# A change to a kernel

A Trainium2 kernel in Tile. Each change is traced through the code before it is run; then its result is given, and at the end why.

## The inputs

From the reference program:

~~~python
kernel_name = 'mk_gnn_preln_d1_gnn_r8_bad59f'
def setup_inputs(seed: int=0):
    np.random.seed(seed)
    _w = jnp.asarray
    def _rec_inputs():
        import jax
        import jax.numpy as jnp
        _gk = jax.random.key(seed)
        x = -0.0003713 + 1 * jax.random.normal(jax.random.fold_in(_gk, 1), (12500, 256), jnp.float32)
        src = jax.random.randint(jax.random.fold_in(_gk, 2), (200000,), 0, 12500, jnp.int32)
        dst = jnp.minimum((12500 * jax.random.uniform(jax.random.fold_in(_gk, 3), (200000,)) ** 2.0).astype(jnp.int32), 99999)
        _o = jnp.argsort(dst, stable=True)
        src = src[_o]
        dst = dst[_o]
        return (x, src, dst)
    x, src, dst = _rec_inputs()
    def _L0_gnn_setup():
        import jax, jax.numpy as jnp
        import numpy as np
        N, HID, HEADS = (6250, 256, 8)
        D = HID // HEADS
        E = 100000
        def _gnn_layer(x, edge_index, Wq, bq, Wk, bk, Wv, bv, Wskip, bskip, gamma, beta):
            n = x.shape[0]
            src, dst = (edge_index[0], edge_index[1])
            q = (x @ Wq + bq).reshape(n, HEADS, D)
            k = (x @ Wk + bk).reshape(n, HEADS, D)
            v = (x @ Wv + bv).reshape(n, HEADS, D)
            logits = jnp.einsum('ehd,ehd->eh', q[dst], k[src]) / jnp.sqrt(jnp.float32(D))
            seg_max = jax.ops.segment_max(logits, dst, num_segments=n)
            expv = jnp.exp(logits - seg_max[dst])
            denom = jax.ops.segment_sum(expv, dst, num_segments=n)
            attn = expv / denom[dst]
            agg = jax.ops.segment_sum(attn[:, :, None] * v[src], dst, num_segments=n)
            out = agg.reshape(n, HID) + (x @ Wskip + bskip)
            h = jax.nn.gelu(out, approximate=False)
            y = x + h
            mu = jnp.mean(y, axis=-1, keepdims=True)
            var = jnp.var(y, axis=-1, keepdims=True)
            return (y - mu) / jnp.sqrt(var + 1e-05) * gamma + beta
        key = jax.random.key(seed)
        ks = jax.random.split(key, 12)
        s = 0.02
        x = jax.random.normal(ks[0], (N, HID), dtype=jnp.float32)
        edge_index = jax.random.randint(ks[1], (2, E), 0, N, dtype=jnp.int64)
        Wq = jax.random.normal(ks[2], (HID, HID), dtype=jnp.float32) * s
        bq = jnp.zeros((HID,), dtype=jnp.float32)
        Wk = jax.random.normal(ks[3], (HID, HID), dtype=jnp.float32) * s
        bk = jnp.zeros((HID,), dtype=jnp.float32)
        Wv = jax.random.normal(ks[4], (HID, HID), dtype=jnp.float32) * s
        bv = jnp.zeros((HID,), dtype=jnp.float32)
        Wskip = jax.random.normal(ks[5], (HID, HID), dtype=jnp.float32) * s
        bskip = jnp.zeros((HID,), dtype=jnp.float32)
        gamma = jnp.ones((HID,), dtype=jnp.float32)
        beta = jnp.zeros((HID,), dtype=jnp.float32)
        return {'x': x, 'edge_index': edge_index, 'Wq': Wq, 'bq': bq, 'Wk': Wk, 'bk': bk, 'Wv': Wv, 'bv': bv, 'Wskip': Wskip, 'bskip': bskip, 'gamma': gamma, 'beta': beta}
    _L0_gnn_all = _L0_gnn_setup()
    _L0_gnn_in = {k: v for k, v in _L0_gnn_all.items() if k in ('Wq', 'bq', 'Wk', 'bk', 'Wv', 'bv', 'Wskip', 'bskip', 'gamma', 'beta')}
    del _L0_gnn_all
    return {'x': x, 'src': src, 'dst': dst, 'L0_gnn_Wq': _L0_gnn_in['Wq'], 'L0_gnn_bq': _L0_gnn_in['bq'], 'L0_gnn_Wk': _L0_gnn_in['Wk'], 'L0_gnn_bk': _L0_gnn_in['bk'], 'L0_gnn_Wv': _L0_gnn_in['Wv'], 'L0_gnn_bv': _L0_gnn_in['bv'], 'L0_gnn_Wskip': _L0_gnn_in['Wskip'], 'L0_gnn_bskip': _L0_gnn_in['bskip'], 'L0_gnn_gamma': _L0_gnn_in['gamma'], 'L0_gnn_beta': _L0_gnn_in['beta']}
~~~

## The kernel

This version passes the check below. Parts that the changes do not touch are left out, as marked.

~~~python
import bisect
import math
from contextlib import ExitStack
import concourse.bass as bass
import concourse.tile as tile
from concourse import mybir
from concourse._compat import with_exitstack
# ... lines 8 to 13 stand in the diff
AF = mybir.ActivationFunctionType
OP = mybir.AluOpType
AX = mybir.AxisListType
SP = mybir.EngineType.SP
ACT = mybir.EngineType.Activation
PE = mybir.EngineType.PE
DVE = mybir.EngineType.DVE
# ... lines 21 to 23 left out
P = 128
HEADS = 8
BIG = 1.0e38
OFF = 1 << 20
EPS = 1e-5
S = 8
K = 3
CH = K * P
WN = 64
NARROW = {0: 0, 2: 32, 1: 64, 3: 96}
WNN = 32
USED = {WNN: 30, WN: 60}
FIN_FIRST, WALKED = 15, 47
HALF = P // 2
SURE = 51
DENSE = 16
SKIP = 6128
FIRST = 72
RUNS = (16, 7, 6, 5, 5, 4, 4, 4, 4, 3, 3, 3, 3, 3, 3, 3)
ROUNDS = ((0, 4), (4, 8), (8, 12), (12, 16))
# ... lines 44 to 49 stand in the diff
NOWHERE = 96.0
IN_RANGE = "every node's number in the tables made on the chip is clamped to the list of nodes"
@with_exitstack
def gnn_kernel(ctx: ExitStack, tc: tile.TileContext, x, src, dst, Wq, bq, Wk, bk, Wv, bv,
               Wskip, bskip, gamma, beta, out):
    nc = tc.nc
    N, HID = x.shape
    E = src.shape[0]
# ... lines 58 to 60 left out
    KV = 2 * HID
    NBLK = N // P + 1
# ... lines 63 to 66 left out
    consts = ctx.enter_context(tc.tile_pool(name="consts", bufs=1))
    h_tab = dram.tile([NP + WN, HID], F32, name="h_tab")
    kv_tab = dram.tile([NP, KV], F32, name="kv_tab")
    ident = consts.tile([P, P], F32, name="ident")
    make_identity(nc, ident)
# ... lines 72 to 86 left out
    def pieces(b3, b, scale):
        with tc.tile_pool(name="pcs", bufs=1) as pool:
# ... lines 89 to 94 left out
            nc.gpsimd.tensor_scalar(left[:, 0, :], b, scale, None, op0=OP.mult)
# ... lines 96 to 112 left out
    def transposed(pool, psum, h):
        ps = psum.tile([P, KC, P], F32, name="ps_t")
        for c in range(KC):
            nc.tensor.transpose(ps[:, c, :], h[:, c * P:(c + 1) * P], ident)
        hT = pool.tile([P, KC, P], F32, name="hT")
        return hT, nc.scalar.copy(hT, ps)
# ... lines 119 to 128 left out
    def project(plan, check):
# ... lines 130 to 135 left out
        def aside(zero, biases):
# ... lines 137 to 141 left out
            for i, (b3, scale) in enumerate(((b_q3, qscale), (b_s3, 1.0), (b_o3, 1.0))):
                yield from pieces(b3, biases[:, i, :], scale)
# ... lines 144 to 148 left out
        with tc.tile_pool(name="proj_c", bufs=1) as cpool, \
                tc.tile_pool(name="proj", bufs=2) as pool, \
                tc.tile_pool(name="proj_ps", bufs=2, space=PSUM) as psum:
# ... lines 152 to 188 left out
            def normalise(i):
# ... lines 190 to 194 left out
                nc.scalar.activation(h_of[g][:, b, :], x_in[g][:, b, :], AF.Relu,
                                     scale=nr[:, b, 1:2], bias=nr[:, b, 0:1])
# ... lines 197 to 201 left out
            def turn(i):
                ps = psum.tile([P, KC, P], F32, name="ps_t")
                h = h_of[group[i]][:, i - starts[group[i]], :]
                for c in range(KC):
                    nc.tensor.transpose(ps[:, c, :], h[:, c * P:(c + 1) * P], ident)
                hT = pool.tile([P, KC, P], F32, name="hT", bufs=4)
                nc.scalar.copy(hT, ps)
# ... lines 209 to 214 left out
            zero = cpool.tile([WN, HID], F32, name="zero")
# ... lines 216 to 223 left out
            for _ in range(WARM):
                nc.tensor.transpose(warm[:, 0, :], ident, ident)
            measured = summed = counted = scaled = normalised = ahead = 0
            rooted, waiting, full, ends = [], [], [], [a + n for a, n in zip(starts, sizes)]
            filler, rest = aside(zero, biases), 0
# ... lines 229 to 257 left out
            rest = next(plan)
            for i in range(NBLK):
# ... lines 260 to 283 left out
                hT = turned.pop(i)
# ... lines 285 to 315 left out
                if rest < 0:
                    rest += 1
                    next(check, None)
                else:
                    rest -= 1
                if rest == 0:
                    rest = next(plan, NBLK)
# ... lines 323 to 327 left out
    def queries(q_tab):
        with tc.tile_pool(name="qry", bufs=2) as pool, \
                tc.tile_pool(name="qry_ps", bufs=2, space=PSUM) as psum:
            for b in range(NBLK):
# ... lines 332 to 340 left out
                nc.scalar.copy(q, ps)
                nc.sync.dma_start(q_tab[b * P:(b + 1) * P, :], q)
    def finish(pool, psum, n, xt, sums, weights, h, b_s, bet, o):
# ... lines 344 to 362 left out
        for b in range(n):
            nc.scalar.activation(o[:, b, :], o[:, b, :], AF.Identity, scale=rstd[:, b:b + 1],
# ... lines 365 to 369 left out
    NST = next(n for n in range(K, P)
               if S * ((n - 1) * (CH - 1) + KL * P - 1) >= E - SKIP + ROOM)
    HOLDS = (NST - 1) * (CH - 1) + KL * P - 1
# ... lines 373 to 381 left out
    near = pl.tile([6 * S, S * WN], BF16, name="near")
    near_n = pl.tile([6 * S, 4 * WNN + 4 * WN], BF16, name="near_n")
    e_tab = dram.tile([NST, 6 * S, CH], BF16, name="e_tab")
    pen_tab = dram.tile([NST, 2, S, CH + 1], BF16, name="pen_tab")
    run_tab = dram.tile([P, SIDE * sum(RUNS) + P], F32, name="run_tab")
    cnt_tab = dram.tile([P, NBLK, DENSE], I16, name="cnt_tab")
    with tc.tile_pool(name="pln", bufs=1) as pool, tc.tile_pool(name="pln_e", bufs=1) as ep, \
            tc.tile_pool(name="pln_ps", bufs=1, space=PSUM) as psum:
        with tc.manual_schedule():
            project(*make_plan(tc, pool, ep, psum, src, dst, N, HOLDS, NST, NT, dram, ident,
# ... lines 392 to 394 left out
    with tc.If(fits > 0) as branch:
        table = dram.tile([S, NT, SUMS], F32, name="table")
        walk_streams(tc, N, HID, NST, KL, many, ident, idx, d0_row, slot_row, near, near_n, e_tab, pen_tab,
                     h_tab, kv_tab, table, x, out, w_q, w_s, one_row, b_q3, b_s3, b_o3,
                     gam, beta, eps, run_tab, cnt_tab, own, Wk, bk, Wv, bv)
    with branch.Else():
# ... lines 401 to 403 left out
        walk_partitions(tc, src, dst, N, NP, HID, ident, flag, q_tab, kv_tab, gtab, dram)
        with tc.tile_pool(name="gfin", bufs=2) as pool, \
                tc.tile_pool(name="gfin_c", bufs=1) as cpool, \
                tc.tile_pool(name="gfin_ps", bufs=2, space=PSUM) as psum:
# ... lines 408 to 438 left out
def fetch_edges(nc, t, a, E, C):
    full, rest = divmod(E, C)
# ... lines 441 to 443 left out
    if rest:
        nc.gpsimd.dma_start(t[full:full + 1, :rest], a[full * C:].rearrange("(p c) -> p c", p=1))
# ... lines 446 to 457 left out
def make_plan(tc, pool, ep, psum, src, dst, N, HOLDS, NST, NT, dram, ident, flag, idx, d0_row,
              slot_row, e_tab, pen_tab, run_tab, own):
    nc = tc.nc
    E = src.shape[0]
    D = P * own.shape[1] // HEADS
    STEP = CH - 1
    SPARE = S * HOLDS - (E - SKIP)
    NR = sum(RUNS)
    C = -(-max(E, SKIP + (S - 1) * HOLDS + STEP * NST + 1) // P)
# ... lines 467 to 483 left out
    ones = pool.tile([P, CH], BF16, name="row_ones")
# ... lines 485 to 499 left out
    step = pool.tile([NST, 1], F32, name="step")
    nc.gpsimd.iota(step, pattern=[[0, 1]], base=0, channel_multiplier=STEP,
                   allow_small_or_imprecise_dtypes=True)
    slot = pool.tile([NST, CH], F32, name="slot_n")
    nc.gpsimd.iota(slot, pattern=[[1, CH]], base=0, channel_multiplier=0,
# ... lines 505 to 518 left out
    sch = pool.tile([NST + 2, S, CH], I32, name="sch", tag="sch")
    nc.gpsimd.memset(sch[NST:], 0)
    d = ep.tile([P, C + 1], F32, name="chk_d")
    def check():
        nc.scalar.copy(d[:, C:], nxt_i)
        for a in range(0, C, C // 3):
            nc.scalar.copy(d[:, a:min(C, a + C // 3)], dst_i[:, a:min(C, a + C // 3)])
# ... lines 526 to 532 left out
    def plan():
# ... lines 534 to 551 left out
        less = pool.tile([P, DENSE + 1, FIRST], BF16, name="less", tag="dch")
        part = pool.tile([P, DENSE + 1], BF16, name="part")
# ... lines 554 to 582 left out
        ps = psum.tile([P, DENSE + 1], F32, name="ps_w")
# ... lines 584 to 596 left out
        at = pool.tile([NST, S], F32, name="at_f")
# ... lines 598 to 725 left out
        def tables():
# ... lines 727 to 729 left out
            pen = pool.tile([NST, S, CH + 1], BF16, name="pen", tag="sch")
            nc.vector.memset(pen[:, :, 0:1], -BIG)
            nc.vector.memset(pen[:, :, CH:], -BIG)
            for s in range(S):
                nc.vector.tensor_tensor(pen[:, s, 1:CH], u[:, s, 1:], u[:, s, :CH - 1],
# ... lines 735 to 740 left out
            yield from each(pen[:, :, 1:CH], pen[:, :, 1:CH], AF.Identity, BIG, low_pen)
# ... lines 742 to 750 left out
            one = row(1)
            for s in range(S):
                nc.vector.tensor_tensor(one[:, s], sf[:, s], nought[:, s], op=OP.subtract)
                if s % 2:
                    yield 1
            stored(1, one)
            for r in (3, 4):
                stored(r, ones[:NST, None, :].to_broadcast([NST, S, CH]))
# ... lines 759 to 763 left out
        sf_wide = pool.tile([NST + 2, S, CH], F32, name="sf", tag="dch")
        sf = sf_wide[:NST]
        for s in range(S + 4):
            if s < S:
                nc.scalar.copy(sf_wide[:, s], sch[:, s])
            if s >= 4:
                ps = psum.tile([P, K, NST + 2], F32, name="ps_i")
                for j in range(K):
                    nc.tensor.transpose(ps[:, j, :], sf_wide[:, s - 4, j * P:(j + 1) * P],
                                        ident[:NST + 2, :NST + 2])
# ... lines 774 to 778 left out
        line = pool.tile([1, 3, S], F32, name="line")
# ... lines 780 to 796 left out
        for i, w in enumerate((WNN, WN)):
# ... lines 798 to 810 left out
        F = NST * S
# ... lines 812 to 829 left out
        nc.vector.tensor_scalar(full, done, float(P), None, op0=OP.is_ge)
# ... lines 831 to 842 left out
        one = pool.tile([1, F], F32, name="one", tag="ge_t")
        nc.vector.memset(one, 1.0)
        gvu = ep.tile([1, 3, F], F32, name="gvu", tag="hd")
        yield from spend(1)
        nc.vector.tensor_tensor_scan(gvu[:, 0], one, more_b, 0.0, op0=OP.mult, op1=OP.add)
# ... lines 848 to 868 left out
        ps = psum.tile([2, P], F32, name="ps_w")
        nc.tensor.transpose(ps, worst, ident)
# ... lines 871 to 874 left out
        nc.tensor.transpose(ps1, both, ident[:2, :2])
# ... lines 876 to 907 left out
        ps = psum.tile([1, 3, P], F32, name="ps_w")
        for i in range(3):
            nc.tensor.transpose(ps[:, i, :], k[:, 5 + i:6 + i], ident)
# ... lines 911 to 926 left out
def make_near(tc, near, near_n):
    nc = tc.nc
    wide = S * WN
    with tc.tile_pool(name="near", bufs=1) as pool:
# ... lines 931 to 944 left out
        for out, cols in ((near, wide), (near_n, near_n.shape[1])):
            shape = [6 * S, cols]
            n = pool.tile(shape, F32, name="near_m")
            if cols == wide:
                iota(n, [[0, S], [1, WN]])
                for s, at in NARROW.items():
                    lo = s * WN + at % WN
                    rest = s * WN + (at + WNN) % WN
                    iota(n[:, lo:lo + WNN], [[1, WNN]])
                    nc.gpsimd.memset(n[:, rest:rest + WNN], NOWHERE)
            else:
                iota(n[:, :P], [[0, 4], [1, WNN]], -1)
                iota(n[:, P:], [[0, 4], [1, WN]], -1)
# ... lines 958 to 968 left out
            if cols == wide:
                iota(grp, [[1, S], [0, WN]])
            else:
                for s, at in NARROW.items():
                    iota(grp[:, at:at + WNN], [[0, WNN]], s)
                iota(grp[:, P:], [[1, 4], [0, WN]], 4)
# ... lines 975 to 985 left out
            if cols < wide:
                ends = pool.tile([6 * S, 1], F32, name="near_e")
                nc.gpsimd.tensor_sub(ends, pick[:, 3:4], pick[:, 5:6])
                for a, w in ((0, WNN), (P, WN)):
                    first = slice(a, a + 4 * w, w)
# ... lines 991 to 993 left out
def walk_streams(tc, N, HID, NST, KL, many, ident, idx, d0_row, slot_row, near, near_n, e_tab, pen_tab, h_tab,
# ... lines 995 to 997 left out
    KV = kv_tab.shape[1]
# ... lines 999 to 1005 left out
    NB2 = (h_tab.shape[0] - WN) // (2 * P)
    NR = sum(RUNS)
# ... lines 1008 to 1013 left out
    def keep(ins):
        before = latest.get(ins.ins.engine)
        if before is not None:
            behind(ins, before)
        latest[ins.ins.engine] = ins.ins.name
        return ins
# ... lines 1020 to 1026 left out
    class Pair:
# ... lines 1028 to 1069 left out
        def turn(self):
            ps = self.ps_h()
            for b in range(2):
                for c in range(KC):
                    self.keep(nc.tensor.transpose(ps[:, b, c, :], self.h[:, b, c * P:(c + 1) * P],
                                                  ident))
            self.hT = self.pool.tile([P, 2, KC, P], F32, name="hT", bufs=1)
            self.keep(nc.scalar.copy(self.hT, ps))
# ... lines 1078 to 1082 left out
        def skip(self, part=None):
            if not part:
                self.ps = self.ps_o()
                self.keep(nc.tensor.matmul(self.ps, one_row, twice(b_s3), start=True, stop=False,
                                           skip_group_check=True))
            for b in range(2) if part is None else (part,):
                for c in range(KC):
                    self.keep(nc.tensor.matmul(self.ps[:, b, :], self.hT[:, b, c, :], w_s[:, c, :],
                                               start=False, stop=False, skip_group_check=True))
        def add(self):
            for b in range(2):
                self.keep(nc.tensor.matmul(self.ps[:, b, :], ident, self.o[:, b, :], start=False,
                                           stop=True, skip_group_check=True))
# ... lines 1096 to 1115 left out
        def normal(self):
            for b in range(2):
                self.keep(nc.scalar.activation(self.g[:, b, :], self.g[:, b, :], AF.Identity,
                                               scale=self.rstd[:, b:b + 1],
# ... lines 1120 to 1136 left out
        def shifted(self):
            self.xb = hot_ps.tile([P, 2, HID], F32, name="ps_hot")
            self.keep(nc.tensor.matmul(self.xb, one_row, twice(b_o3), start=True, stop=False,
                                       skip_group_check=True))
            for b in range(2):
                self.keep(nc.tensor.matmul(self.xb[:, b, :], ident, self.x[:, b, :], start=False,
                                           stop=True, skip_group_check=True))
        def scale(self, first=nc.vector, then=nc.vector):
# ... lines 1145 to 1162 left out
    class Half(Pair):
# ... lines 1164 to 1197 left out
        def store(self, part, queue=nc.sync):
            self.put(self.rows_of(out, self.nodes[part]), self.parts(self.y)[part], queue)
    rest = []
    with ExitStack() as es:
        def pool_of(name, bufs, **kw):
            return es.enter_context(tc.tile_pool(name=name, bufs=bufs, **kw))
        one = pool_of("wk1", 1)
        gath = pool_of("gath", 6)
        early = pool_of("early", 3)
        hold = pool_of("hold", 2)
        hot = pool_of("hot", 2)
        work = pool_of("work", 2)
        fin = pool_of("fin", 2)
        qe_ps = pool_of("qe_ps", 2, space=PSUM)
        hot_ps = pool_of("hot_ps", 2, space=PSUM)
        xt_ps = pool_of("xt_ps", 1, space=PSUM)
        ag_ps = pool_of("ag_ps", 1, space=PSUM)
        ones = one.tile([P, 1], F32, name="ones")
# ... lines 1216 to 1221 stand in the diff
        low = one.tile([P, P], BF16, name="low")
        less_b = one.tile([P, 1], F32, name="less_b")
        nc.vector.memset(pin, BIG)
        wden = []
        for i in range(2):
            t = one.tile([P, S, HEADS], F32, name=f"wden{i}")
# ... lines 1228 to 1231 left out
        dummy = one.tile([1, 2], F32, name="dummy")
# ... lines 1233 to 1237 left out
        step = [dict() for _ in range(NST + 3)]
        def where(s):
            return (0, NARROW[s], WNN) if s in NARROW else (s // 2 - 1, s % 2 * WN, WN)
        def prefetch(c):
            g = step[c]
            g["et"] = early.tile([6 * S, CH], BF16, name="et")
            keep(nc.sync.dma_start(g["et"], e_tab[c]))
        def penalties(c):
            g = step[c]
            g["pen"] = early.tile([P, CH + 1], BF16, name="pen", bufs=2)
            keep(nc.sync.dma_start(g["pen"], bass.AP(
                tensor=pen_tab.tensor, offset=pen_tab.offset + c * 2 * S * (CH + 1),
                ap=[[CH + 1, 2 * S], [0, HEADS], [1, CH + 1]])))
        def windows(c):
            hw = step[c]["hw"] = hold.tile([P, 3, HID], F32, name="hw")
# ... lines 1253 to 1261 left out
        def turn_windows(c, part):
            g = step[c]
            tiles = (range(1), range(1, 3))[part]
            ps = hot_ps.tile([P, 2, KC, P], F32, name="ps_hot")[:, :len(tiles)]
            for r, i in enumerate(tiles):
                for k in range(KC):
                    keep(nc.tensor.transpose(ps[:, :, k, r::2] if part else ps[:, 0, k, :],
                                             g["hw"][:, i, k * P:(k + 1) * P], ident))
            turns(latest[PE], (1, 2)[part])
            g["hwT"] = hold.tile([P, 2, KC, P], F32, name="hwT", bufs=1)[:, :len(tiles)]
# ... lines 1272 to 1281 stand in the diff
            for b in range(n):
                for k in range(KC):
# ... lines 1284 to 1290 stand in the diff
                ins = nc.gpsimd.indirect_dma_start(
                    out=t[:, s, :], out_offset=None, in_=kv_tab[:, :],
                    in_offset=bass.IndirectOffsetOnAxis(ap=idx[:, s, j, c:c + 1], axis=0))
                if s == 0 and behind:
                    tc.add_manual_dep(ins.ins, behind, mybir.DependencyInfo(
                        mybir.DependencyClass.Sync, mybir.DependencyReason.DATA),
                        reason="turn of the gathers")
            step[c].setdefault("kv", []).append(t)
        waiting = []
# ... lines 1300 to 1306 left out
        def turns(behind, n=1):
            for _ in range(n):
                if waiting:
                    gather_row(*waiting.pop(0), behind)
        def gather_next(c, j):
            if c + 2 < NST and j < tiles_of(c + 2):
                t = gath.tile([P, S, KV], F32, name="kv")
                step[c + 2].setdefault("kv", []).append(t)
# ... lines 1315 to 1321 stand in the diff
            turns(latest[PE], (1, 0, 0, 2)[i])
            keep(nc.scalar.activation(step[c]["to_e"][:, i, :], ps[:, :CH], AF.Relu, scale=-1.0,
                                      bias=ones))
        def hot_n(c, j):
            n = near_n.shape[1]
            if j == 0:
                step[c]["to_n"] = (hot.tile([P, K, n], F32, name="to_n", bufs=1) if c < NST - 1
                                   else done[0].spare(n)[:, None, :])
            ps = hot_ps.tile([P, S * WN], F32, name="ps_hot")[:, :n]
            keep(nc.tensor.matmul(ps, step[c]["et"][:, j * P:(j + 1) * P], near_n, start=True,
                                  stop=True))
            turns(latest[PE], (1, 0, 1)[j])
            keep(nc.scalar.activation(step[c]["to_n"][:, j, :], ps, AF.Relu, scale=-1.0,
                                      bias=ones))
        def spread(c, j, half):
# ... lines 1337 to 1347 stand in the diff
            g = step[c]
            assert all(row[1:3] != (c, j) for row in waiting)
            k = g["kv"][j][:, 4 * half:4 * half + 4, :HID].rearrange("p (a b) d -> p a b d", a=2)
            keep(nc.vector.tensor_tensor(k, g["qe", half].rearrange("p b a d -> p a b d"), k,
                                         op=OP.mult))
        def total(c, j):
# ... lines 1354 to 1364 left out
        def turn(c, j):
# ... lines 1366 to 1370 left out
            keep(nc.tensor.transpose(g["xt"][:SH, j * P:(j + 1) * P], g["L"][:, j, :], ident))
            turns(latest[PE], (2, 2, 1)[j])
            if j == 0:
                keep(nc.scalar.copy(g["xt"][:SH, 0:1],
                                    low0 if c == 0 else step[c - 1]["M"][:, CH - 1:]))
        def maxima(c):
# ... lines 1377 to 1379 left out
            M = g["M"] = work.tile([SH, CH], F32, name="M", bufs=1)[:, :n]
            W = g["W"] = work.tile([SH, CH], F32, name="W", bufs=1)[:, :n]
# ... lines 1382 to 1386 left out
        def turn_back(c):
            g = step[c]
            for j in range(tiles_of(c)):
                keep(nc.tensor.transpose(weight(c, j), g["W"][:, j * P:(j + 1) * P],
                                         ident[:SH, :SH]))
        def products(c):
            step[c]["vw"] = [work.tile([P, S, SUMS], F32, name="vw", bufs=K) for _ in range(K)]
        def weights(c, streams=slice(0, S)):
# ... lines 1395 to 1397 left out
            keep(nc.scalar.copy(wden[c % 2][0:1, streams],
                                g["kv"][0][0:1, streams, HID - HEADS:HID]))
            for j in range(1, tiles_of(c)):
                keep(nc.scalar.copy(g["vw"][j][:, :, :HEADS],
                                    weight(c, j).rearrange("p (s h) -> p s h", s=S)))
        def weigh(c, j, streams=slice(0, S), engine=None):
# ... lines 1404 to 1418 left out
        def add_up(c, i, tiles=range(K)):
            g = step[c]
            streams = [s for s in range(S) if where(s)[0] == i]
            if tiles[0] == 0 and i == 0 and c > NST - 3:
                g["ps", i] = (bank(2)() if c == NST - 2 else logits)[:, :SUMS]
            elif tiles[0] == 0:
                g["ps", i] = (hot_ps.tile([P, 2 * HID], F32, name="ps_hot")
                              if i == 1 or i == 2 and c > NST - 3 else
                              ag_ps.tile([P, 2 * HID], F32, name="ps_a"))[:, :SUMS]
            ps = g["ps", i]
            for j in tiles:
                for s in streams:
                    _, at, w = where(s)
                    keep(nc.tensor.matmul(ps[at:at + w, :],
                                          g["to_n"][:, j, i * P + at:i * P + at + w],
                                          g["vw"][j][:, s, :], start=j == 0,
                                          stop=j == tiles_of(c) - 1, skip_group_check=True))
            if tiles[-1] < tiles_of(c) - 1:
# ... lines 1437 to 1443 left out
            def kept():
                keep(nc.scalar.copy(g["sums"][:, i, :], ps))
            def carried(s, copy=nc.scalar.copy):
                at = where(s)[1]
                keep(copy(step[c + 1]["kv"][0][0:1, s, HID - HEADS:], ps[at:at + 1, :]))
# ... lines 1449 to 1470 left out
        rest = due[NST]
        extra = [m for m in rest if m >= SURE]
        rest = [m for m in rest if m < SURE]
# ... lines 1474 to 1490 left out
        def counted(tiles):
            cnt = work.tile([P, NB2 * 2, DENSE], I16, name="cnt", tag="sums_w", bufs=1)
            for lo, hi in ROUNDS:
                ps = ag_ps.tile([P, 2 * HID], F32, name="ps_a")[:, :(hi - lo) * 2 * NB2]
                for n in range(lo, hi):
                    first = sum(RUNS[:n])
                    for r in range(first, first + RUNS[n]):
                        t = tiles[r // FOUR]
                        if t is None:
                            yield r // FOUR
                            t = tiles[r // FOUR]
                        keep(nc.tensor.matmul(
                            ps[:, (n - lo) * 2 * NB2:(n - lo + 1) * 2 * NB2],
                            t[:, r % FOUR, :P], t[:, r % FOUR, P:], start=r == first,
                            stop=r == first + RUNS[n] - 1, skip_group_check=True))
                keep(nc.scalar.copy(cnt[:, :, lo:hi].rearrange("p b n -> p n b"),
                                    ps.rearrange("p (n b) -> p n b", n=hi - lo)))
            keep(nc.sync.dma_start(cnt_tab, cnt))
        def dense_keys():
# ... lines 1510 to 1515 left out
            keep(nc.scalar.activation(low, ident, AF.Copy, scale=-BIG))
            yield
            ps = hot_ps.tile([P, KC, DENSE], F32, name="ps_hot")
            for k in range(KC):
                keep(nc.tensor.transpose(ps[:, k, :], h0[:, k * P:(k + 1) * P],
                                         ident[:DENSE, :DENSE]))
            h0T = fin.tile([P, KC, DENSE], F32, name="h0T", tag="h")
            keep(nc.scalar.copy(h0T, ps))
            yield
            ps = hot_ps.tile([P, KC, KC, P], F32, name="ps_hot")
            for j in range(KC):
                for k in range(KC):
                    keep(nc.tensor.transpose(ps[:, j, k, :], wk[:, k, j * P:(j + 1) * P], ident))
            wkT = fin.tile([P, KC, KC, P], F32, name="wkT", tag="hT", bufs=1)
            keep(nc.scalar.copy(wkT, ps))
            yield
            ps = hot_ps.tile([P, KC, DENSE], F32, name="ps_hot")
            for j in range(KC):
                cols = slice(j * P, (j + 1) * P)
                keep(nc.tensor.matmul(ps[:, j, :], b_q3[:, cols], one_row[:, :DENSE], start=True,
                                      stop=False, skip_group_check=True))
                for k in range(KC):
                    keep(nc.tensor.matmul(ps[:, j, :], w_q[:, k, cols], h0T[:, k, :], start=False,
                                          stop=k == KC - 1, skip_group_check=True))
# ... lines 1540 to 1546 left out
            for k in range(KC):
                for j in range(KC):
                    keep(nc.tensor.matmul(ps[:, k, :], wkT[:, j, k, :],
                                          q0[:, j].rearrange("p h n -> p (h n)"), start=j == 0,
                                          stop=j == KC - 1, skip_group_check=True))
            for j in range(KC):
                keep(nc.tensor.matmul(ps[:, KC, 0:1], q0[:, j].rearrange("p h n -> p (h n)"),
                                      bk_t[:, j:j + 1], start=j == 0, stop=j == KC - 1,
                                      skip_group_check=True))
            keep(nc.scalar.copy(keys, ps[:, :KC, :]))
            keep(nc.scalar.activation(less_b, ps[:, KC, 0:1], AF.Identity, scale=-1.0))
            keep(nc.vector.memset(acc, 0.0))
            yield
        class Dense:
# ... lines 1561 to 1578 left out
            def turn(self):
                ps = hot_ps.tile([P, KC, 2, P], F32, name="ps_hot")
                for k in range(KC):
                    for b in range(2):
                        keep(nc.tensor.transpose(ps[:, k, b, :],
                                                 self.h[:, b, k, :P], ident))
                keep(nc.scalar.copy(self.room[:, 0:4, P:P + 1],
                                    ones[:, None, :].to_broadcast([P, 4, 1])))
                keep(nc.scalar.activation(
                    self.off.rearrange("p b (h n) -> p b h n", h=HEADS),
                    self.cnt[:, :, None, :].to_broadcast([P, 2, HEADS, DENSE]), AF.Relu, scale=-1.0,
                    bias=ones))
                keep(nc.scalar.copy(self.hT, ps.rearrange("p k b n -> p k (b n)")))
            def logits(self):
                ps = hot_ps.tile([P, 2 * P], F32, name="ps_hot")
                for b in range(2):
                    keep(nc.tensor.matmul(
                        ps[:, b * P:(b + 1) * P],
                        self.off[:, b, :], low, start=True, stop=False, skip_group_check=True))
                for k in range(KC):
                    keep(nc.tensor.matmul(ps, keys[:, k, :], self.hT[:, k, :], start=False,
                                          stop=k == KC - 1, skip_group_check=True))
                keep(nc.scalar.activation(self.p, ps, AF.Identity, scale=-1.0, bias=less_b))
            def top(self):
                keep(nc.vector.tensor_reduce(self.least, self.seen, AX.X, OP.min))
            def exps(self):
                keep(nc.scalar.activation(self.seen, self.seen, AF.Exp, scale=-1.0,
                                          bias=self.least))
            def back(self):
                self.ps = hot_ps.tile([P, 2, P], F32, name="ps_hot")
                for b in range(2):
                    keep(nc.tensor.transpose(self.ps[:, b, :], self.p[:, b * P:(b + 1) * P],
                                             ident))
# ... lines 1612 to 1624 left out
        def dense_rows(c):
# ... lines 1626 to 1633 left out
            for k in range(KC):
                keep(nc.tensor.transpose(ps[:, k, :], acc[:, k, :P], ident))
            keep(nc.tensor.transpose(ps[0:1, KC, :], acc[:, 0, P:], ident))
            keep(nc.scalar.copy(z, ps[:, :KC, :].rearrange("p k n -> p (k n)")))
            keep(nc.scalar.copy(den, ps[0:1, KC, :]))
            yield
            ps = hot_ps.tile([P, SUMS], F32, name="ps_hot")[:DENSE]
            for h in range(HEADS):
                cols, at = slice(HEADS + h * D, HEADS + (h + 1) * D), slice(h * DENSE, (h + 1) * DENSE)
                own_cols = slice(h * D, (h + 1) * D)
                keep(nc.tensor.matmul(ps[:, cols], den[:, at], b_v[:, own_cols], start=True,
                                      stop=False, skip_group_check=True))
                for k in range(KC):
                    keep(nc.tensor.matmul(ps[:, cols], z[:, k * P + h * DENSE:k * P + (h + 1) * DENSE],
                                          wv[:, k, own_cols], start=False, stop=k == KC - 1,
                                          skip_group_check=True))
                keep(nc.tensor.matmul(ps[:, h:h + 1], den[:, at], ones[0:1, :], start=True,
                                      stop=True, skip_group_check=True))
            keep(nc.scalar.copy(row, ps[:, HEADS:]))
            keep(nc.scalar.copy(weight, ps[:, :HEADS]))
# ... lines 1654 to 1669 left out
        tiles = [None] * -(-NR // FOUR)
        counts = counted(tiles)
        def count(upto):
            nonlocal_next = count.next
            while nonlocal_next is not None and nonlocal_next < upto:
                tiles[nonlocal_next] = marks(runs, nonlocal_next)
                nonlocal_next = next(counts, None)
            count.next = nonlocal_next
        count.next = next(counts)
        for i in range(S // 2):
            hot_e(0, i)
        count(4)
# ... lines 1682 to 1687 stand in the diff
            spread(0, 0, half)
        count(12)
# ... lines 1690 to 1695 stand in the diff
        for i in range(S // 2):
            hot_e(1, i)
        gather(1, 0, latest[ACT])
        for j in range(K - 1):
            for half in range(2):
                times(0, j, half)
                spread(0, j + 1, half)
            count(len(tiles) if j else 16)
# ... lines 1704 to 1708 left out
        assert len(rest) == 4
        done, banks = [], {}
        def room(i, parts=2):
            if i % 2 == 0:
                room.tile = gath.tile([P, S, KV], F32, name="kv").rearrange("p s d -> p (s d)")
            half = S * KV // parts
            return room.tile[:, i % 2 * half:i % 2 * half + half]
# ... lines 1716 to 1727 left out
        def places(k, most, engines=(SP,)):
            if not rest:
                return []
            assert rest == list(range(rest[0], rest[0] + len(rest)))
            values = loaded(slot_row[0:1, rest[0]:rest[0] + len(rest), k:k + 2], most, keep, engines)
# ... lines 1733 to 1739 left out
        for c in range(NST - 1):
# ... lines 1741 to 1763 left out
            if c == NST - 2:
                for half in range(2):
                    times(c, K - 1, half)
                    spread(c + 1, 0, half)
# ... lines 1768 to 1790 left out
                if before and c < NST - 2:
                    before.scale()
# ... lines 1793 to 1803 left out
                if c == NST - 2:
                    for half in range(2):
                        times(c + 1, 0, half)
# ... lines 1807 to 1832 left out
            if before:
                before.scale()
# ... lines 1835 to 1891 left out
            spread(c + 1, K - 1, 0)
            queries(c + 2, 0)
            total(c + 1, 1)
            weigh(c, 1)
            gather_next(c, 1)
            if pair:
# ... lines 1898 to 1903 stand in the diff
            turn_windows(c + 2, 1)
            if c + 3 < NST:
                prefetch(c + 3)
            if pair:
                pair.gelu()
            next(ending, None)
            turn(c + 1, 1)
            if pair:
                pair.stats()
            if pair:
                table_of(AF.Sqrt)
                pair.root()
# ... lines 1916 to 1921 stand in the diff
            add_up(c, 0, range(K - 1))
            penalties(c + 2)
            hot_e(c + 2, 3)
            before, pair = pair, pair_next
            if c > 1:
                step[c - 2] = None
        assert not waiting
        assert all(next(e, None) is None for e in (making, ending)) and count.next is None
# ... lines 1930 to 1932 left out
        halves = slice(0, S // 2), slice(S // 2, S)
# ... lines 1934 to 1936 left out
        before.scale(nc.gpsimd, nc.gpsimd)
# ... lines 1938 to 2024 left out
        if extra:
            def held(ins):
                return keep(ins) if ins.ins.engine in (SP, ACT) else ins
            with tc.If(many > 0):
                for n, m in enumerate(extra):
# ... lines 2030 to 2034 left out
                    for stage in (p.turn, p.skip, p.divisors, p.divide, p.add, p.gelu,
                                  p.stats, p.root, p.factors, p.normal, p.shifted, p.scale):
# ... lines 2037 to 2040 left out
        for p in (older, early_two[0], last[0], early_two[1], last[1]):
# ... lines 2042 to 2046 left out
            else:
                p.inverse()
                p.placed()
                for part in range(2 if p is older else 4):
                    p.store(part, nc.sync if p is older else nc.gpsimd)
# ... lines 2052 to 2060 left out
        for p in last:
            p.inverse()
            p.placed()
            for part in range(4):
                p.store(part, nc.sync if p is last[0] or part == 3 else nc.scalar)
def walk_partitions(tc, src, dst, N, NP, HID, ident, flag, q_tab, kv_tab, table, dram):
    nc = tc.nc
    E = src.shape[0]
    KV = kv_tab.shape[1]
# ... lines 2070 to 2072 left out
    T = 8
    C = -(-E // (P * T)) * T
    NCHUNK = C // T
    NBLK = NP // P
# ... lines 2077 to 2083 left out
    with tc.tile_pool(name="zero", bufs=1) as pool:
# ... lines 2085 to 2095 left out
    with tc.If(unsorted > 0):
        sort_edges(tc, src_i, dst_i, sorted_d, ident, NBLK)
    same = edge.tile([P, C], F32, name="same")
    slot = edge.tile([P, C], I32, name="slot")
    label = edge.tile([P, 2], F32, name="label")
    with tc.tile_pool(name="prep", bufs=1) as pool:
# ... lines 2102 to 2139 left out
    for c in range(NCHUNK):
        if c + 2 < NCHUNK:
            gather(c + 2)
        qt, kvt = loaded.pop(c)
        X = small.tile([P, HEADS, T + 1], F32, name="X")
        if c:
            nc.scalar.copy(X[:, :, 0], prev_m[:, :, T])
# ... lines 2147 to 2152 left out
        nc.scalar.activation(
            pen[:, :SC].rearrange("p (h t) -> p h t", h=HEADS)[:, :, 1:],
            same[:, None, c * T:(c + 1) * T].to_broadcast([P, HEADS, T]), AF.Copy,
            scale=BIG, bias=-BIG)
# ... lines 2157 to 2177 left out
        nc.scalar.copy(a4[:, :, :, D], w3)
        nc.scalar.copy(A[:, 1:, SUMS:], M[:, :, 1:].rearrange("p h t -> p t h"))
# ... lines 2180 to 2192 left out
    with tc.tile_pool(name="mrg", bufs=1) as pool, \
            tc.tile_pool(name="mrg_ps", bufs=1, space=PSUM) as psum:
# ... lines 2195 to 2201 left out
        part = (firsts, prev_a[:, T, :])
        labT = pool.tile([P, 2, P], F32, name="labT")
        ps = psum.tile([P, 2, P], F32, name="ps_lab")
        for j in range(2):
            nc.tensor.transpose(ps[:, j, :], label[:, j:j + 1].to_broadcast([P, P]), ident)
# ... lines 2207 to 2214 left out
        for j in range(2):
            mT = psum.tile([P, HEADS, P], F32, name="ps_m")
            for h in range(HEADS):
                nc.tensor.transpose(mT[:, h, :],
                                    part[j][:, SUMS + h:SUMS + h + 1].to_broadcast([P, P]), ident)
# ... lines 2220 to 2225 left out
        for i in range(2):
            nc.vector.tensor_max(fac[:, i], best[:, i, 0], best[:, i, 1])
            nc.vector.tensor_sub(fac[:, i], part[i][:, SUMS:], fac[:, i])
        nc.scalar.activation(fac, fac, AF.Exp)
        for i in range(2):
            nc.vector.tensor_mul(heads(scaled[:, i]), heads(part[i][:, :SUMS]),
                                 fac[:, i, :, None].to_broadcast([P, HEADS, D + 1]))
        tri = pool.tile([P, 2, P], F32, name="tri")
        step = pool.tile([P, P], F32, name="step")
        nc.gpsimd.iota(step, pattern=[[-1, P]], base=0, channel_multiplier=1,
                       allow_small_or_imprecise_dtypes=True)
# ... lines 2237 to 2239 left out
        before = pool.tile([P, 2, P], F32, name="before")
# ... lines 2241 to 2260 left out
def sort_edges(tc, src_i, dst_i, sorted_d, ident, nblk):
    nc = tc.nc
    C = dst_i.shape[1]
    with tc.tile_pool(name="srt", bufs=1) as one, tc.tile_pool(name="srt2", bufs=2) as two, \
            tc.tile_pool(name="srt_ps", bufs=1, space=PSUM) as psum:
        lane = one.tile([P, P], F32, name="lane")
        nc.gpsimd.iota(lane, pattern=[[1, P]], base=0, channel_multiplier=0,
                       allow_small_or_imprecise_dtypes=True)
        step = one.tile([P, P], F32, name="s_step")
        nc.gpsimd.iota(step, pattern=[[1, P]], base=0, channel_multiplier=-1,
                       allow_small_or_imprecise_dtypes=True)
        above = one.tile([P, P], F32, name="above")
        below = one.tile([P, P], F32, name="below")
        nc.vector.tensor_scalar(above, step, 0.0, None, op0=OP.is_gt)
        nc.vector.tensor_scalar(below, step, 0.0, None, op0=OP.is_lt)
        ones = one.tile([P, P], F32, name="ones")
        nc.vector.memset(ones, 1.0)
        part = one.tile([P, C], I32, name="part")
        d = one.tile([P, C], F32, name="s_d")
        lo = one.tile([P, C], F32, name="lo")
        hi = one.tile([P, C], F32, name="hi")
        nc.vector.tensor_copy(d, dst_i)
        nc.vector.tensor_scalar(part, dst_i, P - 1, None, op0=OP.bitwise_and)
        nc.vector.tensor_copy(lo, part)
        nc.vector.tensor_scalar(part, dst_i, P.bit_length() - 1, None, op0=OP.arith_shift_right)
        nc.vector.tensor_copy(hi, part)
        base = one.tile([P, nblk], F32, name="base")
# ... lines 2288 to 2304 left out
        nc.tensor.matmul(ps_a, above, base, start=True, stop=True)
        nc.tensor.matmul(ps_b, ones, base, start=True, stop=True)
        tot = one.tile([P, nblk], F32, name="tot")
        cum = one.tile([P, nblk], F32, name="cum")
# ... lines 2309 to 2312 left out
        with tc.For_i(0, C, 1) as i:
# ... lines 2314 to 2317 left out
            nc.tensor.transpose(ps_t[:, 0, :], hl, ident)
            nc.tensor.transpose(ps_t[:, 1, :], dcol.to_broadcast([P, P]), ident)
            hlT = two.tile([P, P], F32, name="hlT")
            nc.scalar.copy(hlT, ps_t[:, 0, :])
# ... lines 2322 to 2330 left out
            at = two.tile([P, 1], I32, name="at")
# ... lines 2332 to 2339 left out
        both = one.tile([P, C, 2], I32, name="both")
# ... lines 2341 to 2364 left out
~~~

## The check

Each version is built for the chip and then run in the instruction-level simulator with its race detector on. The run must end, and the outputs must be finite and agree with the reference within bounds. A version can fail by a data race, a semaphore race, a deadlock, NaN or inf, wrong values, a read of memory that it has not written, or a refusal by the build. The simulator fills memory that was never written with NaN and refuses most reads of bytes that still belong to an earlier tile. Tile gives a tile its slot at its first write; tiles of one tag take their slots in the order in which the code first writes them, while other ready work may be reordered; a deadlock over slots is found when the kernel is built.

## Change 1, to the kernel above

~~~diff
--- before.py
+++ after.py
@@ -8,6 +8,7 @@
 from concourse.bass import ds
 from concourse.masks import make_identity
 F32 = mybir.dt.float32
+F32R = mybir.dt.float32r
 BF16 = mybir.dt.bfloat16
 I16 = mybir.dt.int16
 I32 = mybir.dt.int32
@@ -44,6 +45,7 @@
 SIDE, FOUR = 2, 4
 ONCE = (2, 51)
 START, WARM = 4, 18
+QBUFS = 2, 2
 LANDED, GATHERED, ASIDE, LATER = 2, 4, 12, 14
 PAD = 127.0
 ROOM = 128
@@ -1216,6 +1218,8 @@
         nc.vector.memset(ones, 1.0)
         low0 = one.tile([SH, 1], F32, name="low0")
         nc.vector.memset(low0, -BIG)
+        less = one.tile([P, P], F32R, name="less")
+        nc.scalar.activation(less, ident, AF.Copy, scale=-1.0)
         pin = one.tile([P, 2 * P + 2], F32, name="pin")
         keys = one.tile([P, KC, P], F32, name="keys")
         acc = one.tile([P, KC, P + 1], F32, name="acc")
@@ -1272,10 +1276,8 @@
             keep(nc.scalar.copy(g["hwT"], ps))
         def queries(c, part):
             g = step[c]
-            if part == 0:
-                g["qw"] = hold.tile([P, 3, HID], F32, name="qw")
-            tiles = (slice(0, 1), slice(1, 3))[part]
-            n = tiles.stop - tiles.start
+            n = part + 1
+            g["qw", part] = hold.tile([P, 2, n, HID], F32R, name=f"qw{part}", bufs=QBUFS[part])
             ps = hot_ps.tile([P, 2, HID], F32, name="ps_hot")[:, :n]
             keep(nc.tensor.matmul(ps, one_row, twice(b_q3, n), start=True, stop=False,
                                   skip_group_check=True))
@@ -1284,7 +1286,14 @@
                     keep(nc.tensor.matmul(ps[:, b, :], g["hwT"][:, b, k, :], w_q[:, k, :],
                                           start=False, stop=k == KC - 1, skip_group_check=True))
             turns(latest[PE], (0, 1)[part])
-            keep(nc.scalar.copy(g["qw"][:, tiles, :], ps))
+            keep(nc.scalar.copy(g["qw", part][:, 0], ps))
+            g["rest"] = ps
+        def remainders(c, part):
+            g = step[c]
+            ps = g.pop("rest")
+            keep(nc.tensor.matmul(ps, less, g["qw", part][:, 0], start=False, stop=True,
+                                  skip_group_check=True))
+            keep(nc.scalar.copy(g["qw", part][:, 1], ps))
         def gather(c, j, behind=None):
             t = gath.tile([P, S, KV], F32, name="kv")
             for s in range(S):
@@ -1315,7 +1324,7 @@
                 waiting.extend((t, c + 2, j, s) for s in range(S))
         def hot_e(c, i):
             if i == 0:
-                step[c]["to_e"] = hot.tile([P, S // 2, CH], F32, name="to_e")
+                step[c]["to_e"] = hot.tile([P, S // 2, CH], F32R, name="to_e")
             ps = hot_ps.tile([P, S * WN], F32, name="ps_hot")
             keep(nc.tensor.matmul(ps[:, :CH], near[:, i * P:(i + 1) * P], step[c]["et"],
                                   start=True, stop=True))
@@ -1337,11 +1346,13 @@
             g = step[c]
             ps = qe_ps.tile([P, 2, 2, HID], F32, name="ps_qe")
             for a in range(2):
-                for b in range(2):
-                    r = slice(b * WN, (b + 1) * WN)
-                    keep(nc.tensor.matmul(ps[:, b, a, :],
-                                          g["to_e"][r, 2 * half + a, j * P:(j + 1) * P],
-                                          g["qw"][r, (half + a) * half, :], start=True, stop=True))
+                for i in range(2):
+                    for b in range(2):
+                        r = slice(b * WN, (b + 1) * WN)
+                        keep(nc.tensor.matmul(ps[:, b, a, :],
+                                              g["to_e"][r, 2 * half + a, j * P:(j + 1) * P],
+                                              g["qw", half][r, i, a * half, :], start=i == 0,
+                                              stop=i == 1))
             g["qe", half] = ps
             turns(latest[PE], ((1, 1), (1, 2), (1, 1))[j][half])
         def times(c, j, half):
@@ -1682,6 +1693,7 @@
         for part in range(2):
             turn_windows(0, part)
             queries(0, part)
+            remainders(0, part)
         gather(0, 1, latest[ACT])
         count(8)
         for half in range(2):
@@ -1690,6 +1702,7 @@
         for part in range(2):
             turn_windows(1, part)
             queries(1, part)
+            remainders(1, part)
         for j in range(2, K):
             gather(0, j, latest[ACT])
         windows(2)
@@ -1898,6 +1911,7 @@
                 pair.add()
             next(making, None)
             hot_e(c + 2, 0)
+            remainders(c + 2, 0)
             ahead = dense(c + 1)
             if ahead:
                 ahead.load()
@@ -1916,6 +1930,7 @@
                 table_of(AF.Exp)
             queries(c + 2, 1)
             hot_e(c + 2, 1)
+            remainders(c + 2, 1)
             next(making, None)
             spread(c + 1, K - 1, 1)
             hot_e(c + 2, 2)
~~~

### Trace

1. Hunks in diff order.
   - Adds `F32R`.
   - Adds `QBUFS = 2, 2`.
   - Adds `less` [128,128] F32R in pool `wk1`, written on ScalarE from `ident` with scale -1.
   - `queries`: one `qw` [P,3,256] F32 becomes `qw0` [P,2,1,256] and `qw1` [P,2,2,256], both F32R, with two buffers each.
   - `queries` ends with a copy into plane 0 and keeps the PSUM tile as `g["rest"]`. New `remainders` adds a matmul into that tile and copies it to plane 1.
   - `hot_e`: `to_e` becomes F32R.
   - `spread`: two matmuls (i = 0, 1) per output.
   - Prologue: `remainders` directly after each `queries`.
   - Loop: `remainders(c + 2, 0)` after `hot_e(c + 2, 0)`, and `remainders(c + 2, 1)` after `hot_e(c + 2, 1)`.

2. Index map. The old operand was `g["qw"][r, (half + a) * half, :]`. Half 0 gave window 0 for both a. Half 1 gave windows 1 and 2. Old part 0 wrote window 0 and part 1 wrote 1:3. The new read is `g["qw", half][r, i, a * half, :]`: half 0 gives row 0 of `qw0`, and half 1 gives rows 0 and 1 of `qw1`. With `n = part + 1`, the sizes are 1 and 2. The mapping is the same, and the key `("qw", half)` is the one that `queries` stores under `("qw", part)`.

3. Shapes in `remainders`. Part 0: `ps` [128,1,256], moving operand `[:, 0]` [128,1,256]. Part 1: `ps` [128,2,256], moving 512 columns. The output is 2 x 256 x 4 = 2048 bytes, exactly one bank. `less` is 128x128. Both operands are SBUF F32R and the output is fp32 PSUM.

4. Does the added matmul accumulate or overwrite? The bias matmul uses `start=True` over all n rows, and the `hwT` matmuls use `start=False`. The has_written bits are therefore set on every column. The Trainium skill's PSUM page says that `last_mm` has no effect and that engine accesses leave the bits alone. The earlier `stop=k == KC - 1` does not end the ability to add. `start=False` gives q - high, where high is what the copy rounded into F32R. The tile stays owned, because its release depends on all accessors, `remainders` included. Could the matmul overtake the first copy? It reads plane 0, which that copy writes, and writes the bytes that the copy reads, so Tile places a wait for both.

5. Values. `to_e` is Relu(1 - ps), meant as a 0/1 selection, so F32R should not alter it. Multiplying by -1 is exact, so plane 0 plus plane 1 restores q up to rounding of the small remainder. If the copy does not round, the sum is still right. The lines that compute `near` are partly omitted, but the integer design is visible in the bf16 operands. No wrong value follows.

6. PSUM groups in `spread`. `ps` is [P,2,2,256] fp32: b steps 2048 bytes, so b = 0 is one bank and b = 1 the next. Sequence in bank 0: a=0,i=0 start; a=0,i=1 add; a=1,i=0 start; a=1,i=1 add. The start at a=1 clears bits for the whole bank, but not data, and the a=0 sum is finished by then. Putting the i loop inside a is what keeps this right. Had a been innermost, the second start would have cleared an open group.

7. Row tiles. r = 0:64 and 64:128 are different row tiles and can overlap, but b sends them to different banks. Both i passes of one b use the same row tile. No bank conflict appears. Output M is 128, so a forced full `col_grp` for float32r costs nothing. The Trainium skill does not forbid float32r at K = 64.

8. Slots of `qw0` and `qw1`. Prologue: steps 0 and 1 take two slots. Trip c = 0: `queries(2, 0)` comes after `spread(1, K-1, 0)` and needs a slot. Step 0's reads came in `spread(0, ...)`, all earlier. `queries(2, 1)` precedes `spread(1, K-1, 1)`, so steps 1 and 2 are live together: two slots, enough. A middle trip is identical. On the last trips, the lines that cut off c + 2 = NST are left out.

9. `ps_hot` has two slots, and `keep` chains each engine in code order. Between `queries(c+2, 0)` (tile A) and `remainders(c+2, 0)` stand `total`, `weigh`, `gather_next`, `pair.add`, `next(making)` and `hot_e`. `hot_e` takes tile B, and its matmul and Relu need nothing from `remainders`. `pair.add` writes an older `ps_o` tile.
   What if `making` is `dense_keys`? Its visible stages take one `ps_hot` tile and copy it before the yield. Then the order is A held, B for the stage, C for `hot_e`. Slots come from a free pool, so C takes B's place after B's last read, which precedes C in code. A strict rotation would have deadlocked here, but the described allocator does not rotate.

10. Are other `ps_hot` tiles held across this window? `shifted` holds `self.xb` until `scale`, and `before.scale()` is printed before `queries(c+2, 0)`. The reader of `Dense.back`'s tile is left out, so its place cannot be checked. Part 1: queries A, `hot_e` B, remainders; exactly two. `next(making)` follows `remainders`. `g["rest"]` is popped before the other part sets it.

11. ScalarE and PE neighbours. PE at `remainders` waits for the ScalarE copy from `queries`, already ahead of `hot_e`'s Relu in the chain. ScalarE's plane 1 copy then waits for that matmul. Every edge points backwards in code. The `turns` calls keep their number, so `waiting` still drains and the assert in `times` still holds.

12. `less` is written before any `remainders` and read only there, so each read has its writer. Its activation is outside `keep`, but Tile orders the read after it.

13. Space. Old `qw`: 2 x 3072 = 6144 bytes. New: 2 x 2048 + 2 x 4096 = 12288 bytes, plus 512 for `less`; growth is 6656 bytes per partition. `kv` alone takes 6 x 16384 bytes and `vw` 3 x 8448. Many tile lists are omitted, so the total cannot be formed. This remains the main route to a refusal.

14. Weighing. Accumulation, indices, banks and slots hold on the printed lines. The riskiest new access is the late matmul into a PSUM tile already read, closed by `start=False` over bits that the bias matmul set and by the tile's ownership lasting to `remainders`. What stays open is SBUF room first, then a held `ps_hot` tile in omitted lines. The forecast is a pass, with moderate confidence.

Verdict before the run: it passes the check (chance of passing: 64 in 100).

### Result

The version passed the check. It also gave the right result on a Trainium2 chip.

## Why change 1 passed

A near version deadlocked:

~~~text
DeadlockException: Deadlock detected!
Tile qw0_2664 (needed by I-2669, InstTensorCopy from kernel.py::1289) is waiting for a slot of tag 'qw0' (without tag= or offset=, a tile's tag is its name) of pool 'hold' (bufs=1); all of that tag's slots are held by qw0_2533.
If the tiles on a line above must be live at the same time, raise bufs= for their tag or give some of them another tag.
  line 2376, in kernel: with _tile.TileContext(nc) as tc:
~~~

From that version to this one:

~~~diff
--- before.py
+++ after.py
@@ -46,5 +46,5 @@
 ONCE = (2, 51)
 START, WARM = 4, 18
-QBUFS = 1, 2
+QBUFS = 2, 2
 LANDED, GATHERED, ASIDE, LATER = 2, 4, 12, 14
 PAD = 127.0
~~~

The tightest place is the prologue. `queries(0, 0)` fills `qw0` for step 0. `queries(1, 0)` then fills `qw0` for step 1, before the loop that calls `spread(0, j + 1, half)`. That loop still reads step 0's `qw0` for tiles 1 and 2. Two `qw0` tiles must therefore live together, and `QBUFS = 2, 2` gives them two slots.

The near version differs only in `QBUFS = 1, 2`. Its message stops the copy `keep(nc.scalar.copy(g["qw", part][:, 0], ps))` into `qw0_2664`, with the one slot held by `qw0_2533`. These are likely steps 1 and 0, since the message names no step. The reads that would free the slot are TensorE matmuls of `spread`, later in code. `keep` holds them behind the matmul of `remainders(1, 0)`, which reads what that copy writes. In the main loop one `qw0` would suffice, because `spread(c + 1, K - 1, 0)` precedes `queries(c + 2, 0)`. `qw1` needs two there too, since `queries(c + 2, 1)` precedes `spread(c + 1, K - 1, 1)`.

The rule comes from the message: tiles of one tag that are live at the same time need that many `bufs`, or some of them need another tag. The old `qw`, in pool `hold` with two buffers, had the same cover. The near version failed at build, so no program existed. The present version passed the simulator and, separately, gave the right result on the chip.

The trace in hindsight. Step 8 decided it: "steps 0 and 1 take two slots" is the overlap that the near version could not hold. It did not spell out that `spread(0, 1, 0)` and `spread(0, 2, 0)` keep step 0's `qw0` alive past `queries(1, 0)`. The recounts agree: 6144 bytes before, 12288 after, 512 for `less`, growth 6656, and a 2048-byte stride over `b` in `spread`. Step 9 guessed what `making` is, and steps 10 and 13 rested on left-out lines. The pass settles the doubts about SBUF room and a held `ps_hot` tile for this build.

To carry over. When a tile is split into separately tagged parts, count for each new tag how many steps are live at once, in the prologue as well as in the loop. Follow each part to its last read in code order before choosing its `bufs`.
